# A change to a kernel

A Trainium2 kernel in Tile for eight cores. Each change is traced through the code before it is run; then its result is given, and at the end why.

## The inputs

From the reference program:

~~~python
kernel_name = 'mk_recurrent_d1_jaxref_r4_187eda'
~~~

The reference program's inputs, by name, type and shape, before any split over the cores:

~~~text
L0_attn_x: bfloat16 [2, 2048, 512]
L0_attn_norm_w: bfloat16 [512]
L0_attn_norm_b: bfloat16 [512]
L0_attn_x_proj_w: bfloat16 [256, 512]
L0_attn_dt_proj_w: bfloat16 [512, 128]
L0_attn_dt_proj_b: bfloat16 [512]
L0_attn_A_log: bfloat16 [512, 64]
L0_attn_D_param: bfloat16 [512]
L0_attn_out_proj_w: bfloat16 [512, 512]
L0_ffn_wa: bfloat16 [512, 16]
L0_ffn_rg: bfloat16 [16, 512, 256]
L0_ffn_rgb: bfloat16 [16, 256]
L0_ffn_rw1: bfloat16 [16, 512, 256]
L0_ffn_rb1: bfloat16 [16, 256]
L0_ffn_rw2: bfloat16 [16, 256, 512]
L0_ffn_rb2: bfloat16 [16, 512]
L0_ffn_sg: bfloat16 [2, 512, 256]
L0_ffn_sgb: bfloat16 [2, 256]
L0_ffn_sw1: bfloat16 [2, 512, 256]
L0_ffn_sb1: bfloat16 [2, 256]
L0_ffn_sw2: bfloat16 [2, 256, 512]
L0_ffn_sb2: bfloat16 [2, 512]
~~~

## The kernel

This version passes the check below. Parts that the changes do not touch are left out, as marked.

~~~python
from concourse import mybir
import concourse.bass as bass
from concourse.masks import make_identity
from concourse.kernels.custom_comms.mesh import tile_mesh_allgather_device, tile_mesh_alltoall_device
F32 = mybir.dt.float32
BF = mybir.dt.bfloat16
AF = mybir.ActivationFunctionType
ALU = mybir.AluOpType
RG = [list(range(8))]
EPS = 1e-5
NT = 16
NR = 4
ND = 5
E_R, E_S = 16, 2
def input_shard_spec():
    own = ("core_b", "hbm")
    return {
        "L0_attn_dt_proj_w": (own, None),
        "L0_attn_dt_proj_b": (own,),
        "L0_attn_A_log": (own, None),
    }
def kernel(tc, ins, outs):
    nc = tc.nc
    V, A, G, T, S = nc.vector, nc.scalar, nc.gpsimd, nc.tensor, nc.sync
# ... lines 25 to 31 left out
    with tc.sbuf_pool(name="const", bufs=1) as cp, \
         tc.sbuf_pool(name="work", bufs=2) as wp, \
         tc.tile_pool(name="dram", bufs=1, space=bass.MemoryType.DRAM) as dp, \
# ... lines 35 to 37 left out
        def mtile(shape, dtype=F32):
            return psM.tile(shape, dtype, tag="m", name="m")
        A.preload_act_table_set("natural_log_exp_and_others")
        ident = cp.tile([128, 128], BF, name="ident")
        make_identity(nc, ident[:])
        ones = cp.tile([1, 128], BF, name="ones")
        V.memset(ones[:], 1.0)
        al = wp.tile([128, 64], BF, name="al", bufs=1)
# ... lines 46 to 49 left out
        ae = wp.tile([128, 64], BF, name="ae", bufs=1)
        A.activation(ae[:], al[:], AF.Exp)
        hm = wp.tile([128, 2], F32, name="hm", bufs=1)
        V.tensor_reduce(hm[:], ident[:].rearrange("p (s h c) -> p h s c", s=4, h=2), axis=mybir.AxisListType.XY, op=ALU.add)
        Ast = cp.tile([128, 128], BF, name="Ast")
        for h in range(2):
            V.tensor_scalar(Ast[:, 64 * h:64 * h + 64], ae[:], hm[:, h:h + 1], -1.0, op0=ALU.mult, op1=ALU.mult)
        selq = cp.tile([64, 2, 128], BF, name="selq")
# ... lines 58 to 60 left out
        onec = cp.tile([64, 1], BF, name="onec")
        V.memset(onec[:], 1.0)
        nw = cp.tile([128, 4], BF, name="nw")
        nb = cp.tile([128, 4], BF, name="nb")
        dpar = cp.tile([128, 4], BF, name="dpar")
        for t_, k_ in ((nw, "attn_norm_w"), (nb, "attn_norm_b"), (dpar, "attn_D_param")):
            S.dma_start(out=t_[:], in_=g[k_].rearrange("(k p) -> p k", p=128))
        nwf = cp.tile([128, 4], F32, name="nwf")
        V.tensor_copy(nwf[:], nw[:])
        dparf = cp.tile([128, 4], F32, name="dparf")
        V.tensor_copy(dparf[:], dpar[:])
        wown = cp.tile([128, 128], BF, name="wown")
        bown = cp.tile([128, 128], BF, name="bown")
        wob = wp.tile([128, 2, 128], BF, name="wob", bufs=1)
        dtb = cp.tile([1, 128], BF, name="dtb")
        S.dma_start(out=wob[:, 0, :], in_=g["attn_norm_w"][bass.ds(qoff, 128)].partition_broadcast(128))
        S.dma_start(out=wob[:, 1, :], in_=g["attn_norm_b"][bass.ds(qoff, 128)].partition_broadcast(128))
        def perm(t2):
            return t2.rearrange("p (h s c) -> p s h c", h=2, s=4)
        for t_, k_ in ((wown, 0), (bown, 1)):
            V.tensor_copy(t_[:].rearrange("p (s h c) -> p s h c", s=4, h=2), perm(wob[:, k_, :]))
        S.dma_start(out=dtb[:], in_=g["attn_dt_proj_b"].unsqueeze(0))
        xpw = wp.tile([128, 2, 512], BF, name="xpw", tag="big", bufs=1)
        S.dma_start(out=xpw[:], in_=g["attn_x_proj_w"].rearrange("(a p) d -> p a d", p=128))
        wdr = cp.tile([128, 4, 128], BF, name="wdr")
        wB = cp.tile([128, 4, 64], BF, name="wB")
        wCd = cp.tile([128, 4, 2, 64], BF, name="wCd")
        wBd = cp.tile([128, 4, 2, 64], BF, name="wBd")
        wraw = wp.tile([128, 4, 256], BF, name="wraw", tag="xsT", bufs=1)
# ... lines 90 to 102 left out
        bdr = cp.tile([128, 1], F32, name="bdr")
        V.tensor_copy(bdr[:], psb[:, 0:1])
        bBn = cp.tile([128, 1], F32, name="bBn")
        bCn = cp.tile([128, 1], F32, name="bCn")
        bBbc = cp.tile([1, 64], BF, name="bBbc")
        for j, (dst, lo) in enumerate(((bBn, 128), (bCn, 192))):
# ... lines 109 to 117 left out
        dtw = wp.tile([128, 128], BF, name="dtw", bufs=1)
        S.dma_start(out=dtw[:], in_=g["attn_dt_proj_w"])
        dtwT = cp.tile([128, 128], BF, name="dtwT")
        ps = mtile([128, 128], BF)
        T.transpose(ps[:], dtw[:], ident[:])
        V.tensor_copy(dtwT[:].rearrange("p (s h c) -> p s h c", s=4, h=2), perm(ps[:]))
        dtbp = cp.tile([1, 128], BF, name="dtbp")
        V.tensor_copy(dtbp[:].rearrange("p (s h c) -> p s h c", s=4, h=2), perm(dtb[:]))
        bdD = [dp.tile([2, 64 * 4160], BF, name=f"bdD{i}") for i in range(ND)]
        XD = [dp.tile([2, 8, 17408], BF, name=f"XD{i}") for i in range(ND)]
        bcD = [dp.tile([128, 64], BF, name=f"bcD{i}") for i in range(ND)]
        zt = wp.tile([128, 512], BF, name="zt", bufs=1)
        G.memset(zt[:], 0.0)
        def zero_fill(i):
            for e in range(2):
                S.dma_start(out=XD[i][e, :, 0:16384].rearrange("g (p f) -> p g f", p=32),
                            in_=zt[0:32].unsqueeze(1).to_broadcast([32, 8, 512]))
            for h in range(2):
                S.dma_start(out=bdD[i][h, 0:64 * 4096].rearrange("(p a f) -> p a f", p=64, a=8),
                            in_=zt[0:64].unsqueeze(1).to_broadcast([64, 8, 512]))
        NB = 6
        Cw = [[cp.tile([128, 64, 32], BF, name=f"Cw{i}_{o}") for o in range(2)] for i in range(1)]
        B2s = [cp.tile([128, 128], BF, name=f"B2s{i}") for i in range(NB)]
# ... lines 141 to 145 left out
        Hb = [cp.tile([128, 2 + 4096], BF, name=f"H{i}") for i in range(2)]
        p1 = cp.tile([128, 4096], BF, name="p1")
        for i in range(2):
            G.memset(Hb[i][:, 0:2], 0.0)
        carry0 = cp.tile([128, 2, 16], BF, name="carry0")
        V.memset(carry0[:], 0.0)
        def rstd(var, n, both, nm):
            v1 = wp.tile([128, n], F32, name=nm + "v1")
            V.tensor_scalar(v1[:], var, EPS, None, op0=ALU.add)
            if both:
                rv = wp.tile([128, n], F32, name=nm + "rv")
# ... lines 157 to 159 left out
            ln = wp.tile([128, n], F32, name=nm + "ln")
            A.activation(ln[:], v1[:], AF.Ln)
            r = wp.tile([128, n], F32, name=nm + "r")
# ... lines 163 to 165 left out
        def front(i0, n):
            W = n * 128
            xt = wp.tile([128, 2, 512], BF, name="xt")
            xo = wp.tile([128, 2, 128], BF, name="xo")
# ... lines 170 to 176 left out
            st = wp.tile([128, 4, 6], F32, name="st")
            mv = wp.tile([128, 4, 2], F32, name="mv")
# ... lines 179 to 185 left out
            xso = wp.tile([128, 2, 128], BF, name="xso")
# ... lines 187 to 192 left out
            xsT = wp.tile([128, 4, 256], BF, name="xsT", bufs=1)
# ... lines 194 to 202 left out
            drT = wp.tile([128, 256], BF, name="drT", bufs=1)
# ... lines 204 to 208 left out
            Cn = wp.tile([128, 256], BF, name="Cn", bufs=3)
# ... lines 210 to 214 left out
            Bn = wp.tile([128, 2, 64], BF, name="Bn", bufs=3)
            A.activation(Bn[:, 0:n, :], ps[:, 0:W].rearrange("p (n o t) -> p n o t", n=n, o=2)[:, :, 0, :], AF.Identity, bias=bBn[:, 0:1])
            yield
            bcp = wp.tile([64, 2, 64], BF, name="bcp", bufs=1)
# ... lines 219 to 222 left out
            qs = wp.tile([64, 2], F32, name="qs", bufs=4)
# ... lines 224 to 229 left out
            rz = wp.tile([128, 2, 128], F32, name="rz", bufs=1)
            A.activation(rz[:, 0:n, :], psz[:, 0:n, :], AF.Relu)
            nz = wp.tile([128, 2, 128], F32, name="nz", bufs=1)
# ... lines 233 to 237 left out
            dt = wp.tile([128, 2, 128], BF, name="dt", bufs=1)
            V.tensor_tensor(dt[:, 0:n, :], rz[:, 0:n, :], nz[:, 0:n, :], op=ALU.add)
            dtx = wp.tile([128, 2, 128], BF, name="dtx", bufs=4)
            V.tensor_tensor(dtx[:, 0:n, :], dt[:, 0:n, :], xso[:, 0:n, :], op=ALU.mult)
            yield
            for j in range(n):
# ... lines 244 to 249 left out
                dtD = wp.tile([128, 2, 64], BF, name="dtD", bufs=3)
                A.activation(dtD[:].rearrange("p o t -> p (o t)"), psd[:], AF.Copy)
                for e in range(2):
                    S.dma_start(out=XD[i % ND][e].rearrange("g (c w) -> g c w", c=16)[:, :, 0:64],
                                in_=dtD[:, e, :])
                yield
                psd = mtile([128, 64], BF)
                T.transpose(psd[:], dtx[0:64, j, :], ident[0:64, 0:64])
                dx1 = wp.tile([128, 64], BF, name="dx1")
                A.activation(dx1[:], psd[:], AF.Copy)
                S.dma_start(out=bcD[i % ND][:], in_=dx1[:])
                yield
                psq = mtile([128, 64])
                for h in range(2):
                    for k in range(4):
                        T.matmul(psq[64 * h:64 * h + 64, :], xsT[:, k, j * 128 + 64:j * 128 + 128], wB[:, k, :], start=(k == 0), stop=False)
                    T.matmul(psq[64 * h:64 * h + 64, :], ones[:, 0:64], bBbc[:], start=False, stop=True)
                B2 = B2s[i % NB]
                for h in range(2):
                    A.activation(B2[64 * h:64 * h + 64, 64 * h:64 * h + 64], psq[64 * h:64 * h + 64, :], AF.Copy)
                fr[i] = (qs, Bn, Cn, j, B2, dtx)
                yield
        ysb_t = {}
        bd_t = {}
        cout_t = {}
        hst = {}
        def fl(t4):
            return t4[:].rearrange("p G c t -> p (G c) t")
        def mine(k):
            return fr[k // 2], 16 * (k % 2)
        def load(i):
            X = wp.tile([128, 2, 1024], BF, name="X", bufs=2)
            for e in range(2):
                S.dma_start(out=X[:, e, :], in_=XD[i % ND][e, :, 0:16384].rearrange("g (c f) -> g c f", c=16))
            bd = wp.tile([128, 64, 64], BF, name="bd", bufs=2)
            for h in range(2):
                S.dma_start(out=bd[64 * h:64 * h + 64].rearrange("p t c -> p (t c)"), in_=bdD[i % ND][h, 0:64 * 4096].rearrange("(p f) -> p f", p=64))
            bd_t[i] = bd, X
        def pre_u1(k):
            i, gh = k // 2, k % 2
            qs, Bn, Cn, j, B2, dtx = fr[i]
            bc = wp.tile([128, 2, 16, 64], BF, name="bc")
            for h in range(2):
                for Gi in range(2):
                    r0 = 64 * Gi + 32 * gh + 16 * h
                    S.dma_start(out=bc[64 * h:64 * h + 64, Gi].rearrange("p c t -> p (c t)"),
                                in_=bcD[i % ND][r0:r0 + 16, :].rearrange("c t -> (c t)").partition_broadcast(64))
            u1 = wp.tile([128, 2, 16, 64], BF, name="u1", bufs=2)
            G.tensor_tensor(fl(u1), fl(bc), Bn[:, j, :].unsqueeze(1).to_broadcast([128, 32, 64]), op=ALU.mult)
            hst.setdefault(k, {})["u1"] = u1
        def expo(k, e, jb):
            i, gh = k // 2, k % 2
            if jb == 0:
                hst.setdefault(k, {})[e] = wp.tile([128, 2, 16, 64], BF, name=f"E{e}", bufs=(1, 1, 2)[e])
            Eo = hst[k][e]
            pa = psA.tile([128, 2, 512], F32, name="pa")
            X = bd_t[i][1]
            xs_ = ((0,), (1,), (0, 1))[e]
            for n_, o in enumerate(xs_):
                for Gi in range(2):
                    r0 = 64 * Gi + 32 * gh
                    T.matmul(pa[:, Gi, :], Ast[r0:r0 + 32, :], X[r0:r0 + 32, o, jb * 512:(jb + 1) * 512],
                             start=(n_ == 0), stop=(n_ == len(xs_) - 1), tile_position=(r0, 0))
            A.activation(Eo[:, :, jb * 8:jb * 8 + 8, :].rearrange("p G c t -> p G (c t)"), pa[:], AF.Exp)
        def mcorr(k):
            d = hst[k]
            m = wp.tile([128, 2, 16, 64], BF, name="mm", bufs=1)
            V.tensor_tensor(fl(m), fl(d[1]), fl(d["u1"]), op=ALU.mult)
            corr = wp.tile([128, 2, 16], BF, name="corr")
            d["cin"] = cout_t.pop(k - 2) if k >= 2 else carry0
            V.tensor_tensor(corr[:], d[2][:, :, :, 0], d["cin"][:], op=ALU.mult)
            G.memset(d[2][:, :, :, 0], 0.0)
            d["m"], d["corr"] = m, corr
        def pvm(k, b8):
            d = hst[k]
            i, gh = k // 2, k % 2
            Gi, jb = b8 // 2, b8 % 2
            js = slice(jb * 8, jb * 8 + 8)
            cb = Gi * 32 + gh * 16 + jb * 8
            pv = psV.tile([128, 8, 64], F32, name="pv")
            T.matmul(pv[:], fr[i][4][:], bd_t[i][0][:, :, cb:cb + 8].rearrange("p t c -> p c t"), start=True, stop=False)
            T.matmul(pv[:].rearrange("p c t -> p (c t)"), ident[:], d["m"][:, Gi, js, :].rearrange("p c t -> p (c t)"), start=False, stop=False)
            T.matmul(pv[:, :, 0], ident[:], d["corr"][:, Gi, js], start=False, stop=True)
            d["pv", b8] = pv
        def scan(k, b8):
            d = hst[k]
            Gi, jb = b8 // 2, b8 % 2
            o0 = 1 + (k % 2) * 2048 + b8 * 512
            V.tensor_tensor_scan(Hb[k // 2 % 2][:, o0:o0 + 512],
                                 d[2][:, Gi, jb * 8:jb * 8 + 8, :].rearrange("p c t -> p (c t)"),
                                 d.pop(("pv", b8))[:].rearrange("p c t -> p (c t)"), initial=0.0, op0=ALU.mult, op1=ALU.add)
        def p1f(k):
            d = hst[k]
            H = Hb[k // 2 % 2]
            o0 = (k % 2) * 2048
            pk = p1[:, o0:o0 + 2048]
            V.tensor_tensor(pk, d[0][:].rearrange("p G c t -> p (G c t)"), H[:, o0:o0 + 2048], op=ALU.mult)
            V.tensor_tensor(pk.rearrange("p (G c t) -> p G c t", G=2, c=16)[:, :, :, 0], d[0][:, :, :, 0], d["cin"][:], op=ALU.mult)
            cout = wp.tile([128, 2, 16], BF, name="cout", bufs=4)
            G.tensor_copy(cout[:], H[:, 1 + o0:2049 + o0].rearrange("p (G c t) -> p G c t", G=2, c=16)[:, :, :, 63])
            cout_t[k] = cout
            hst.pop(k)
        def ccopy(i):
            qs, Bn, Cn, j, B2, dtx = fr[i]
            for o in range(2):
                for h in range(2):
                    dst = Cw[0][o][64 * h:64 * h + 64].rearrange("p (a t) m -> p a (t m)", a=4)[:, :, h:h + 15 * 34 + 1:34]
                    A.activation(dst, Cn[64 * h:64 * h + 64, j * 128 + 64 * o:j * 128 + 64 * o + 64].rearrange("p (a b) -> p a b", a=4), AF.Copy)
        def contract(i):
            qs, Bn, Cn, j, B2, dtx = fr[i]
            rd = i // 4
            if i % 4 == 0:
                ysb_t[rd] = wp.tile([128, 8, 64], BF, name="ysb", bufs=3)
            Sq = wp.tile([64, 2, 128], BF, name="Sq")
            V.tensor_scalar(Sq[:], selq[:], qs[:, j:j + 1], None, op0=ALU.mult)
            py = mtile([128, 2, 64])
            def at(base, t):
                return base.rearrange("p (gh G c t) -> p G gh c t", gh=2, G=2, c=16)[:, :, :, :, t]
            for o, src in ((1, Hb[i % 2][:, 1:4097]), (0, p1[:])):
                if o == 0:
                    for h in range(2):
                        T.matmul(py[:, 0, :], Sq[:, h, :], dtx[0:64, j, :].rearrange("p (s h c) -> p h s c", s=4, h=2)[:, h],
                                 start=(h == 0), stop=False, skip_group_check=True)
                for b in range(16):
                    for a in range(4):
# ... lines 375 to 380 left out
        LAST = 2 * NT - 1
        def cycle(k):
            if k % 2 and k >= 1 and (k + 3) // 2 < NT:
                load((k + 3) // 2)
# ... lines 385 to 417 left out
        xown = cp.tile([128, 4, 512], BF, name="xown")
        xn1 = cp.tile([128, 4, 512], BF, name="xn1")
        xn1T = cp.tile([128, 4, 512], BF, name="xn1T")
        gt = cp.tile([128, 4, 512], BF, name="gt")
        def ffn():
            for rd in range(NR):
                for bb in range(2):
                    S.dma_start(out=xown[64 * bb:64 * bb + 64, rd, :],
                                in_=xf[bass.DynSlice(bb * 2048 + rd * 512 + (pid // 2) * 128 + pid % 2, 64, 2), :])
            st = wp.tile([128, 4, 6], F32, name="st")
            mv = wp.tile([128, 4, 2], F32, name="mv")
            for j in range(4):
                V.bn_stats(st[:, j, :], xown[:, j, :])
                V.bn_aggr(mv[:, j, :], st[:, j, :])
            r = rstd(mv[:, :, 1], 4, False, "o")
            for j in range(4):
                V.tensor_scalar(xn1[:, j, :], xown[:, j, :], mv[:, j, 0:1], r[:, j:j + 1], op0=ALU.subtract, op1=ALU.mult)
                ps = mtile([128, 4, 128], BF)
                for k in range(4):
                    T.transpose(ps[:, k, :], xn1[:, j, k * 128:(k + 1) * 128], ident[:])
                V.tensor_copy(xn1T[:, :, j * 128:(j + 1) * 128], ps[:])
                yield
            wa = wp.tile([128, 4, 16], BF, name="wa", bufs=1)
            S.dma_start(out=wa[:], in_=g["ffn_wa"].rearrange("(k p) e -> p k e", p=128))
            psl = mtile([128, 4, 16])
            for j in range(4):
                for k in range(4):
                    T.matmul(psl[:, j, :], xn1T[:, k, j * 128:(j + 1) * 128], wa[:, k, :], start=(k == 0), stop=(k == 3))
            aff = wp.tile([128, 4, 16], F32, name="aff", bufs=1)
            A.activation(aff[:], psl[:], AF.Exp, scale=-1.0)
            V.tensor_scalar(aff[:], aff[:], 1.0, None, op0=ALU.add)
            V.reciprocal(aff[:], aff[:])
            yield
            iot = wp.tile([128, 16], F32, name="iot", bufs=1)
            G.iota(iot[:], pattern=[[1, 16]], base=0, channel_multiplier=0, allow_small_or_imprecise_dtypes=True)
            comb = wp.tile([128, 4, 18], BF, name="comb", bufs=1)
            V.memset(comb[:], 1.0)
            for j in range(4):
                m8 = wp.tile([128, 8], F32, name="m8")
                V.max(m8[:], aff[:, j, :])
                ssum = wp.tile([128, 1], F32, name="ssum")
                V.tensor_tensor(ssum[:], m8[:, 0:1], m8[:, 1:2], op=ALU.add)
                V.reciprocal(ssum[:], ssum[:])
                i8 = wp.tile([128, 8], mybir.dt.uint32, name="i8")
                V.max_index(i8[:], m8[:], aff[:, j, :])
                i8f = wp.tile([128, 2], F32, name="i8f")
                V.tensor_copy(i8f[:], i8[:, 0:2])
                oh = wp.tile([128, 16], F32, name="oh")
                V.tensor_scalar(oh[:], iot[:], i8f[:, 0:1], None, op0=ALU.is_equal)
                V.scalar_tensor_tensor(oh[:], iot[:], i8f[:, 1:2], oh[:], op0=ALU.is_equal, op1=ALU.add)
                V.scalar_tensor_tensor(comb[:, j, 0:16], oh[:], ssum[:, 0:1], aff[:, j, :], op0=ALU.mult, op1=ALU.mult)
                yield
            combT = cp.tile([18, 512], BF, name="combT")
            for j in range(4):
                ps = mtile([18, 128], BF)
                T.transpose(ps[:], comb[:, j, :], ident[:])
                V.tensor_copy(combT[:, j * 128:(j + 1) * 128], ps[:])
            cD = dp.tile([18, 512], BF, name="cD")
            S.dma_start(out=cD[:], in_=combT[:])
            gbt = cp.tile([128, 18, 2], F32, name="gbt")
            b1t = cp.tile([128, 18, 2], F32, name="b1t")
            gbr = wp.tile([36, 128], BF, name="gbr", bufs=1)
            b1r = wp.tile([36, 128], BF, name="b1r", bufs=1)
            for t_, dst, rn, sn in ((gbr, gbt, "ffn_rgb", "ffn_sgb"), (b1r, b1t, "ffn_rb1", "ffn_sb1")):
                S.dma_start(out=t_[0:32, :], in_=g[rn].rearrange("e (a f) -> (e a) f", a=2))
                S.dma_start(out=t_[32:36, :], in_=g[sn].rearrange("e (a f) -> (e a) f", a=2))
                ps = mtile([128, 36], BF)
                T.transpose(ps[:], t_[:], ident[0:36, 0:36])
                V.tensor_copy(dst[:].rearrange("p e a -> p (e a)"), ps[:])
            b2 = cp.tile([18, 512], BF, name="b2")
            S.dma_start(out=b2[0:16, :], in_=g["ffn_rb2"])
            S.dma_start(out=b2[16:18, :], in_=g["ffn_sb2"])
            acc = cp.tile([128, 4, 512], F32, name="acc")
            for j in range(4):
                po = mtile([128, 512])
                T.matmul(po[:], combT[:, j * 128:(j + 1) * 128], b2[:], start=True, stop=False)
                T.matmul(po[:], ident[:], xn1[:, j, :], start=False, stop=True)
                V.tensor_copy(acc[:, j, :], po[:])
                yield
            ffs.update(gbt=gbt, b1t=b1t, acc=acc, cD=cD)
        ffs = {}
        def ffn_phase(es):
            gbt, b1t, acc, cD = ffs["gbt"], ffs["b1t"], ffs["acc"], ffs["cD"]
            ne = len(es)
            yh = wp.tile([128, 2, 3, 2, 512], BF, name="yh", tag="big", bufs=1)
            yall, h1all = yh[:, 0], yh[:, 1]
            w2all = wp.tile([128, 3, 2, 512], BF, name="w2all", bufs=1)
            cbc = wp.tile([128, 3, 512], BF, name="cbc", bufs=1)
            nr = len([e for e in es if e < 16])
            S.dma_start(out=cbc[:, 0:nr, :].rearrange("p e t -> p (e t)"), in_=cD[es[0]:es[0] + nr, :].rearrange("e t -> (e t)").partition_broadcast(128))
            for n_, e in enumerate(es):
                rg, r1, r2, ee = (g["ffn_rg"], g["ffn_rw1"], g["ffn_rw2"], e) if e < 16 else (g["ffn_sg"], g["ffn_sw1"], g["ffn_sw2"], e - 16)
                wg = wp.tile([128, 4, 256], BF, name="wg")
                w1 = wp.tile([128, 4, 256], BF, name="w1")
                S.dma_start(out=wg[:], in_=rg[ee].rearrange("(k p) f -> p k f", p=128))
                S.dma_start(out=w1[:], in_=r1[ee].rearrange("(k p) f -> p k f", p=128))
                S.dma_start(out=w2all[:, n_], in_=r2[ee].rearrange("(a p) d -> p a d", p=128))
                for w_, b_, d_ in ((wg, gbt, yall), (w1, b1t, h1all)):
                    for a in range(2):
                        pg = mtile([128, 512])
                        for k in range(4):
                            T.matmul(pg[:], w_[:, k, a * 128:(a + 1) * 128], xn1T[:, k, :], start=(k == 0), stop=(k == 3))
                        A.activation(d_[:, n_, a, :], pg[:], AF.Identity, bias=b_[:, e, a:a + 1])
                        yield
            yf = yall[:, 0:ne].rearrange("p e a t -> p (e a t)")
            gi_ = A.activation(yf, yf, AF.Gelu)
            A.preload_act_table_set("natural_log_exp_and_others")
            yield
            V.tensor_tensor(yf, yf, h1all[:, 0:ne].rearrange("p e a t -> p (e a t)"), op=ALU.mult)
            for n_ in range(nr):
                for a in range(2):
                    G.tensor_tensor(yall[:, n_, a, :], yall[:, n_, a, :], cbc[:, n_, :], op=ALU.mult)
            yield
            for j in range(4):
                po = mtile([128, 512])
                for n_ in range(ne):
                    for a in range(2):
                        T.matmul(po[:], yall[:, n_, a, j * 128:(j + 1) * 128], w2all[:, n_, a, :], start=(n_ == 0 and a == 0), stop=(n_ == ne - 1 and a == 1))
                V.tensor_tensor(acc[:, j, :], acc[:, j, :], po[:], op=ALU.add)
                yield
        def ffn_gate():
            acc = ffs["acc"]
            for j in range(4):
                ex = wp.tile([128, 512], F32, name="ex", bufs=1)
                A.activation(ex[:], acc[:, j, :], AF.Exp, scale=-1.0)
                V.tensor_scalar(ex[:], ex[:], 1.0, None, op0=ALU.add)
                V.reciprocal(ex[:], ex[:])
                V.tensor_tensor(gt[:, j, :], acc[:, j, :], ex[:], op=ALU.mult)
                yield
        WoTp = cp.tile([128, 4, 512], BF, name="WoTp")
        WoTD = cp.tile([128, 4, 512], BF, name="WoTD")
        def prep_out():
            wo = wp.tile([128, 4, 512], BF, name="wo", tag="big", bufs=1)
            S.dma_start(out=wo[:], in_=g["attn_out_proj_w"].rearrange("(a p) d -> p a d", p=128))
            for k in range(4):
                ps = mtile([128, 4, 128], BF)
                for a in range(4):
                    T.transpose(ps[:, a, :], wo[:, a, k * 128:(k + 1) * 128], ident[:])
                V.tensor_scalar(WoTD[:, k, :], ps[:].rearrange("p a o -> p (a o)"), dparf[:, k:k + 1], None, op0=ALU.mult)
                yield
            for qp in range(2):
                for h in range(2):
                    ps = mtile([128, 4, 128], BF)
                    for a in range(4):
                        for q2 in range(2):
                            d0 = (2 * qp + q2) * 128 + h * 64
                            T.transpose(ps[64 * q2:64 * q2 + 64, a, :], wo[:, a, d0:d0 + 64], ident[:])
                    V.tensor_copy(WoTp[:, qp * 2 + h, :], ps[:].rearrange("p a o -> p (a o)"))
                    yield
        def finish(rd):
            ys = ysb_t.pop(rd)
            yr = wp.tile([128, 8, 64], BF, name="yr")
            tile_mesh_alltoall_device(tc, yr[:], ys[:], replica_groups=RG)
            for _ in range(8):
                yield
            yT = wp.tile([128, 4, 128], BF, name="yT")
            ps = mtile([128, 4, 128], BF)
            for rp in range(4):
                T.transpose(ps[:, rp, :], yr[:, 2 * rp:2 * rp + 2, :].rearrange("p r c -> p (r c)"), ident[:])
            V.tensor_copy(yT[:], ps[:])
            yield
            po = mtile([128, 512])
            for k in range(4):
                T.matmul(po[:], xn1T[:, k, rd * 128:(rd + 1) * 128], WoTD[:, k, :], start=(k == 0), stop=False, skip_group_check=True)
            for bb in range(2):
                for qp in range(2):
                    for h in range(2):
                        lhs = yT[:, bb * 2 + qp, :].rearrange("p (t h) -> p h t", h=2)[:, h, :]
                        T.matmul(po[64 * bb:64 * bb + 64, :], lhs, WoTp[:, qp * 2 + h, :], start=False, stop=(qp == 1 and h == 1), skip_group_check=True)
            yield
            sg = wp.tile([128, 512], F32, name="sg", bufs=1)
            V.tensor_tensor(sg[:], po[:], gt[:, rd, :], op=ALU.mult)
            res = wp.tile([128, 512], BF, name="res")
            V.tensor_tensor(res[:], sg[:], xown[:, rd, :], op=ALU.add)
            allr = wp.tile([128, 8, 512], BF, name="allr", tag="big", bufs=1)
            tile_mesh_allgather_device(tc, allr[:], res[:], "R p f -> S p R f", replica_groups=RG)
# ... lines 594 to 596 left out
        def back():
            yield from ffn()
            yield from prep_out()
            for k in range(6):
                yield from ffn_phase(list(range(3 * k, 3 * k + 3)))
            yield from ffn_gate()
            for rd in range(NR):
                while done[0] < 8 * rd + 8:
                    yield
                yield from finish(rd)
        def fronts():
            for i0 in range(2, NT, 2):
                if i0 < ND:
                    for i in range(i0, min(i0 + 2, ND)):
                        zero_fill(i)
                yield from front(i0, 2)
                while done[0] < 2 * i0 - 4:
                    yield
        done = [-1]
        fq, bq = fronts(), back()
        def slot():
            next(fq, None)
            next(bq, None)
        def need(i):
            while i < NT and i not in fr:
                next(fq)
        f0 = front(0, 1)
        next(f0)
        zero_fill(0)
        for _ in f0:
# ... lines 627 to 630 left out
        for _ in f1:
# ... lines 632 to 654 left out
~~~

## The check

Each version is built for the chip and then run in the instruction-level simulator with its race detector on. The run must end, and the outputs must be finite and agree with the reference within bounds. A version can fail by a data race, a semaphore race, a deadlock, NaN or inf, wrong values, a read of memory that it has not written, or a refusal by the build. The simulator fills memory that was never written with NaN and refuses most reads of bytes that still belong to an earlier tile. Tile gives a tile its slot at its first write; tiles of one tag take their slots in the order in which the code first writes them, while other ready work may be reordered; a deadlock over slots is found when the kernel is built.

## Change 1, to the kernel above

~~~diff
--- before.py
+++ after.py
@@ -271,7 +271,6 @@
                 yield
         ysb_t = {}
         bd_t = {}
-        cout_t = {}
         hst = {}
         def fl(t4):
             return t4[:].rearrange("p G c t -> p (G c) t")
@@ -316,9 +315,13 @@
             m = wp.tile([128, 2, 16, 64], BF, name="mm", bufs=1)
             V.tensor_tensor(fl(m), fl(d[1]), fl(d["u1"]), op=ALU.mult)
             corr = wp.tile([128, 2, 16], BF, name="corr")
-            d["cin"] = cout_t.pop(k - 2) if k >= 2 else carry0
-            V.tensor_tensor(corr[:], d[2][:, :, :, 0], d["cin"][:], op=ALU.mult)
-            G.memset(d[2][:, :, :, 0], 0.0)
+            if k >= 2:
+                o0 = 1 + (k % 2) * 2048
+                d["cin"] = Hb[(k // 2 - 1) % 2][:, o0:o0 + 2048].rearrange("p (G c t) -> p G c t", G=2, c=16)[:, :, :, 63]
+            else:
+                d["cin"] = carry0[:]
+            V.tensor_tensor(corr[:], d[2][:, :, :, 0], d["cin"], op=ALU.mult)
+            V.memset(d[2][:, :, :, 0], 0.0)
             d["m"], d["corr"] = m, corr
         def pvm(k, b8):
             d = hst[k]
@@ -344,10 +347,7 @@
             o0 = (k % 2) * 2048
             pk = p1[:, o0:o0 + 2048]
             V.tensor_tensor(pk, d[0][:].rearrange("p G c t -> p (G c t)"), H[:, o0:o0 + 2048], op=ALU.mult)
-            V.tensor_tensor(pk.rearrange("p (G c t) -> p G c t", G=2, c=16)[:, :, :, 0], d[0][:, :, :, 0], d["cin"][:], op=ALU.mult)
-            cout = wp.tile([128, 2, 16], BF, name="cout", bufs=4)
-            G.tensor_copy(cout[:], H[:, 1 + o0:2049 + o0].rearrange("p (G c t) -> p G c t", G=2, c=16)[:, :, :, 63])
-            cout_t[k] = cout
+            V.tensor_tensor(pk.rearrange("p (G c t) -> p G c t", G=2, c=16)[:, :, :, 0], d[0][:, :, :, 0], d["cin"], op=ALU.mult)
             hst.pop(k)
         def ccopy(i):
             qs, Bn, Cn, j, B2, dtx = fr[i]
@@ -435,7 +435,7 @@
                 ps = mtile([128, 4, 128], BF)
                 for k in range(4):
                     T.transpose(ps[:, k, :], xn1[:, j, k * 128:(k + 1) * 128], ident[:])
-                V.tensor_copy(xn1T[:, :, j * 128:(j + 1) * 128], ps[:])
+                A.activation(xn1T[:, :, j * 128:(j + 1) * 128], ps[:], AF.Copy)
                 yield
             wa = wp.tile([128, 4, 16], BF, name="wa", bufs=1)
             S.dma_start(out=wa[:], in_=g["ffn_wa"].rearrange("(k p) e -> p k e", p=128))
@@ -448,34 +448,54 @@
             V.tensor_scalar(aff[:], aff[:], 1.0, None, op0=ALU.add)
             V.reciprocal(aff[:], aff[:])
             yield
-            iot = wp.tile([128, 16], F32, name="iot", bufs=1)
-            G.iota(iot[:], pattern=[[1, 16]], base=0, channel_multiplier=0, allow_small_or_imprecise_dtypes=True)
             comb = wp.tile([128, 4, 18], BF, name="comb", bufs=1)
             V.memset(comb[:], 1.0)
+            oh = wp.tile([128, 2, 4, 16], BF, name="oh", bufs=1)
+            ohs = wp.tile([128, 4, 16], BF, name="ohs", bufs=1)
             for j in range(4):
                 m8 = wp.tile([128, 8], F32, name="m8")
                 V.max(m8[:], aff[:, j, :])
                 ssum = wp.tile([128, 1], F32, name="ssum")
                 V.tensor_tensor(ssum[:], m8[:, 0:1], m8[:, 1:2], op=ALU.add)
                 V.reciprocal(ssum[:], ssum[:])
+                V.tensor_scalar(c12[:, j, :], m8[:, 0:2], ssum[:, 0:1], None, op0=ALU.mult)
                 i8 = wp.tile([128, 8], mybir.dt.uint32, name="i8")
                 V.max_index(i8[:], m8[:], aff[:, j, :])
                 i8f = wp.tile([128, 2], F32, name="i8f")
                 V.tensor_copy(i8f[:], i8[:, 0:2])
-                oh = wp.tile([128, 16], F32, name="oh")
-                V.tensor_scalar(oh[:], iot[:], i8f[:, 0:1], None, op0=ALU.is_equal)
-                V.scalar_tensor_tensor(oh[:], iot[:], i8f[:, 1:2], oh[:], op0=ALU.is_equal, op1=ALU.add)
-                V.scalar_tensor_tensor(comb[:, j, 0:16], oh[:], ssum[:, 0:1], aff[:, j, :], op0=ALU.mult, op1=ALU.mult)
-                yield
-            combT = cp.tile([18, 512], BF, name="combT")
+                for o in range(2):
+                    V.tensor_scalar(oh[:, o, j, :], iot[:], i8f[:, o:o + 1], None, op0=ALU.is_equal)
+                V.tensor_scalar(comb[:, j, 0:16], oh[:, 0, j, :], c12[:, j, 0:1], None, op0=ALU.mult)
+                V.scalar_tensor_tensor(comb[:, j, 0:16], oh[:, 1, j, :], c12[:, j, 1:2], comb[:, j, 0:16], op0=ALU.mult, op1=ALU.add)
+                yield
+            V.tensor_tensor(ohs[:], oh[:, 0], oh[:, 1], op=ALU.add)
+            psp = mtile([128, 5, 16])
+            for j in range(4):
+                for jj in range(j + 1):
+                    T.matmul(psp[:, j, :], (tri if jj == j else ones128)[:], ohs[:, jj, :], start=(jj == 0), stop=(jj == j))
+            for jj in range(4):
+                T.matmul(psp[:, 4, :], ones128[:], ohs[:, jj, :], start=(jj == 0), stop=(jj == 3))
+            base = wp.tile([128, 5, 16], F32, name="base", bufs=1)
+            V.tensor_copy(base[:], psp[:])
+            V.tensor_tensor(base[:, 0:4, :], base[:, 0:4, :], iot512[:].unsqueeze(1).to_broadcast([128, 4, 16]), op=ALU.add)
+            yield
+            dstf = wp.tile([128, 2, 4], F32, name="dstf", bufs=1)
+            for o in range(2):
+                sel = wp.tile([128, 4, 16], F32, name="sel")
+                V.tensor_tensor(sel[:], oh[:, o], base[:, 0:4, :], op=ALU.mult)
+                V.tensor_reduce(dstf[:, o, :], sel[:], axis=mybir.AxisListType.X, op=ALU.add)
+            V.tensor_copy(dsti[:], dstf[:])
+            cntf = wp.tile([128, 1], F32, name="cntf", bufs=1)
+            V.tensor_reduce(cntf[:], base[:, 4, :], axis=mybir.AxisListType.X, op=ALU.max)
+            V.tensor_copy(cnti[:], cntf[:])
+            for j in range(4):
+                scatter(j)
+                yield
             for j in range(4):
                 ps = mtile([18, 128], BF)
                 T.transpose(ps[:], comb[:, j, :], ident[:])
-                V.tensor_copy(combT[:, j * 128:(j + 1) * 128], ps[:])
-            cD = dp.tile([18, 512], BF, name="cD")
-            S.dma_start(out=cD[:], in_=combT[:])
-            gbt = cp.tile([128, 18, 2], F32, name="gbt")
-            b1t = cp.tile([128, 18, 2], F32, name="b1t")
+                A.activation(combT[:, j * 128:(j + 1) * 128], ps[:], AF.Copy)
+                yield
             gbr = wp.tile([36, 128], BF, name="gbr", bufs=1)
             b1r = wp.tile([36, 128], BF, name="b1r", bufs=1)
             for t_, dst, rn, sn in ((gbr, gbt, "ffn_rgb", "ffn_sgb"), (b1r, b1t, "ffn_rb1", "ffn_sb1")):
@@ -483,65 +503,177 @@
                 S.dma_start(out=t_[32:36, :], in_=g[sn].rearrange("e (a f) -> (e a) f", a=2))
                 ps = mtile([128, 36], BF)
                 T.transpose(ps[:], t_[:], ident[0:36, 0:36])
-                V.tensor_copy(dst[:].rearrange("p e a -> p (e a)"), ps[:])
-            b2 = cp.tile([18, 512], BF, name="b2")
+                A.activation(dst[:].rearrange("p e a -> p (e a)"), ps[:], AF.Copy)
             S.dma_start(out=b2[0:16, :], in_=g["ffn_rb2"])
             S.dma_start(out=b2[16:18, :], in_=g["ffn_sb2"])
-            acc = cp.tile([128, 4, 512], F32, name="acc")
+            yield
+        CAP = 512
+        def scatter(j):
+            for o in range(2):
+                G.indirect_dma_start(out=Xd[:, :], out_offset=bass.IndirectOffsetOnAxis(ap=dsti[:, o, j:j + 1], axis=0),
+                                     in_=xn1[:, j, :], in_offset=None)
+        def zero_rows(lo, n):
+            for ee in range(0, 16, 4):
+                S.dma_start(out=Xd[ee * CAP:(ee + 4) * CAP, :].rearrange("(e r) d -> r e d", e=4)[lo:lo + n],
+                            in_=zt[:].unsqueeze(1).to_broadcast([128, 4, 512]))
+        Xd = dp.tile([16 * CAP, 512], BF, name="Xd")
+        Od = dp.tile([16 * CAP, 512], BF, name="Od")
+        iot = cp.tile([128, 16], F32, name="iot")
+        G.iota(iot[:], pattern=[[1, 16]], base=0, channel_multiplier=0, allow_small_or_imprecise_dtypes=True)
+        iot512 = cp.tile([128, 16], F32, name="iot512")
+        G.iota(iot512[:], pattern=[[CAP, 16]], base=0, channel_multiplier=0, allow_small_or_imprecise_dtypes=True)
+        ones128 = cp.tile([128, 128], BF, name="ones128")
+        V.memset(ones128[:], 1.0)
+        tri = cp.tile([128, 128], BF, name="tri")
+        G.affine_select(out=tri[:], in_=ones128[:], pattern=[[1, 128]], compare_op=ALU.is_gt, fill=0.0, base=0, channel_multiplier=-1)
+        c12 = cp.tile([128, 4, 2], F32, name="c12")
+        dsti = cp.tile([128, 2, 4], mybir.dt.uint32, name="dsti")
+        cnti = cp.tile([128, 1], mybir.dt.uint32, name="cnti")
+        combT = cp.tile([18, 512], BF, name="combT")
+        gbt = cp.tile([128, 18, 2], F32, name="gbt")
+        b1t = cp.tile([128, 18, 2], F32, name="b1t")
+        b2 = cp.tile([18, 512], BF, name="b2")
+        acc = cp.tile([128, 4, 512], F32, name="acc")
+        def wload(e):
+            rg, r1, ee = (g["ffn_rg"], g["ffn_rw1"], e) if e < 16 else (g["ffn_sg"], g["ffn_sw1"], e - 16)
+            wg = wp.tile([128, 4, 256], BF, name="wg")
+            w1 = wp.tile([128, 4, 256], BF, name="w1")
+            S.dma_start(out=wg[:], in_=rg[ee].rearrange("(k p) f -> p k f", p=128))
+            S.dma_start(out=w1[:], in_=r1[ee].rearrange("(k p) f -> p k f", p=128))
+            return wg, w1
+        def w2load(e):
+            r2, ee = (g["ffn_rw2"], e) if e < 16 else (g["ffn_sw2"], e - 16)
+            w2 = wp.tile([128, 2, 512], BF, name="w2", bufs=3)
+            S.dma_start(out=w2[:], in_=r2[ee].rearrange("(a p) d -> p a d", p=128))
+            return w2
+        def xload(e, ch):
+            xe = wp.tile([128, 512], BF, name="xe")
+            S.dma_start(out=xe[:], in_=Xd[e * CAP + ch * 128:e * CAP + ch * 128 + 128, :])
+            return xe
+        def pre_routed(e, ws, xe, gp, hp):
+            xeT = wp.tile([128, 4, 128], BF, name="xeT")
+            ps = mtile([128, 4, 128], BF)
+            for k in range(4):
+                T.transpose(ps[:, k, :], xe[:, k * 128:(k + 1) * 128], ident[:])
+            A.activation(xeT[:], ps[:], AF.Copy)
+            yield
+            for w_, b_, d_ in ((ws[0], gbt, gp), (ws[1], b1t, hp)):
+                pg = mtile([128, 2, 128])
+                for a in range(2):
+                    for k in range(4):
+                        T.matmul(pg[:, a, :], w_[:, k, a * 128:(a + 1) * 128], xeT[:, k, :], start=(k == 0), stop=(k == 3))
+                for a in range(2):
+                    A.activation(d_[:, a, :], pg[:, a, :], AF.Identity, bias=b_[:, e, a:a + 1])
+                yield
+        def pre_shared(e, ws, gp, hp):
+            for w_, b_, d_ in ((ws[0], gbt, gp), (ws[1], b1t, hp)):
+                for a in range(2):
+                    pg = mtile([128, 512])
+                    for k in range(4):
+                        T.matmul(pg[:], w_[:, k, a * 128:(a + 1) * 128], xn1T[:, k, :], start=(k == 0), stop=(k == 3))
+                    A.activation(d_[:, a, :], pg[:], AF.Identity, bias=b_[:, e, a:a + 1])
+                    yield
+        def out_routed(e, ch, y, w2):
+            po = mtile([128, 512])
+            for a in range(2):
+                T.matmul(po[:], y[:, a, :], w2[:, a, :], start=(a == 0), stop=(a == 1))
+            ob = wp.tile([128, 512], BF, name="ob")
+            A.activation(ob[:], po[:], AF.Copy)
+            S.dma_start(out=Od[e * CAP + ch * 128:e * CAP + ch * 128 + 128, :], in_=ob[:])
+            yield
+        def moe():
+            ws = wload(16)
+            for ph in range(2):
+                es = [16, 17, 0, 1, 2, 3] if ph == 0 else list(range(4, 16))
+                yh = wp.tile([128, 2, 3072], BF, name="yh", tag="big", bufs=1)
+                view = {}
+                off = 0
+                for e in es:
+                    n = 1024 if e >= 16 else 256
+                    view[e] = [yh[:, q, off:off + n].rearrange("p (a t) -> p a t", a=2) for q in range(2)]
+                    off += n
+                xe = xload(es[0], 0) if es[0] < 16 else None
+                for n_, e in enumerate(es):
+                    nxt = es[n_ + 1] if n_ + 1 < len(es) else (4 if ph == 0 else None)
+                    wn = wload(nxt) if nxt is not None else None
+                    xn = xload(nxt, 0) if nxt is not None and nxt < 16 and n_ + 1 < len(es) else None
+                    if e >= 16:
+                        yield from pre_shared(e, ws, *view[e])
+                    else:
+                        yield from pre_routed(e, ws, xe, *view[e])
+                    ws, xe = wn, xn
+                A.activation(yh[:, 0, :], yh[:, 0, :], AF.Gelu)
+                if ph == 1:
+                    overflow()
+                A.preload_act_table_set("natural_log_exp_and_others")
+                w2n = w2load(es[0])
+                w2s = []
+                for n_, e in enumerate(es):
+                    gp, hp = view[e]
+                    G.tensor_tensor(gp, gp, hp, op=ALU.mult)
+                    if n_ == 0:
+                        yield
+                        yield
+                    w2, w2n = w2n, (w2load(es[n_ + 1]) if n_ + 1 < len(es) else None)
+                    if e >= 16:
+                        w2s.append(w2)
+                        if e == 17:
+                            yield
+                            for j in range(4):
+                                for hf in range(2):
+                                    cs = slice(hf * 256, hf * 256 + 256)
+                                    ts = slice(j * 128, j * 128 + 128)
+                                    po = mtile([128, 256])
+                                    T.matmul(po[:], ident[:], xn1[:, j, cs], start=True, stop=False)
+                                    T.matmul(po[:], combT[:, ts], b2[:, cs], start=False, stop=False)
+                                    for q in range(2):
+                                        for a in range(2):
+                                            T.matmul(po[:], view[16 + q][0][:, a, ts], w2s[q][:, a, cs], start=False, stop=(q == 1 and a == 1))
+                                    A.activation(acc[:, j, cs], po[:], AF.Copy)
+                                    yield
+                    else:
+                        yield from out_routed(e, 0, gp, w2)
+        def overflow():
+            cnt = nc.values_load(cnti[0:1, 0:1], min_val=0, max_val=512)
+            with tc.If(cnt > 128):
+                for ch in range(1, CAP // 128):
+                    zero_rows(ch * 128, 128)
+                for j in range(4):
+                    scatter(j)
+                for ch in range(1, CAP // 128):
+                    for e in range(16):
+                        yo = wp.tile([128, 2, 2, 128], BF, name="yo", bufs=1)
+                        for _ in pre_routed(e, wload(e), xload(e, ch), yo[:, 0], yo[:, 1]):
+                            pass
+                        A.activation(yo[:, 0], yo[:, 0], AF.Gelu)
+                        V.tensor_tensor(yo[:, 0], yo[:, 0], yo[:, 1], op=ALU.mult)
+                        for _ in out_routed(e, ch, yo[:, 0], w2load(e)):
+                            pass
+        def ffn_gate():
+            gts = []
+            def gather(j):
+                gs = []
+                for o in range(2):
+                    gg = wp.tile([128, 512], BF, name=f"gg{o}")
+                    G.indirect_dma_start(out=gg[:], out_offset=None, in_=Od[:, :],
+                                         in_offset=bass.IndirectOffsetOnAxis(ap=dsti[:, o, j:j + 1], axis=0))
+                    gs.append(gg)
+                gts.append(gs)
+            gather(0)
+            gather(1)
+            for _ in range(5):
+                yield
             for j in range(4):
-                po = mtile([128, 512])
-                T.matmul(po[:], combT[:, j * 128:(j + 1) * 128], b2[:], start=True, stop=False)
-                T.matmul(po[:], ident[:], xn1[:, j, :], start=False, stop=True)
-                V.tensor_copy(acc[:, j, :], po[:])
-                yield
-            ffs.update(gbt=gbt, b1t=b1t, acc=acc, cD=cD)
-        ffs = {}
-        def ffn_phase(es):
-            gbt, b1t, acc, cD = ffs["gbt"], ffs["b1t"], ffs["acc"], ffs["cD"]
-            ne = len(es)
-            yh = wp.tile([128, 2, 3, 2, 512], BF, name="yh", tag="big", bufs=1)
-            yall, h1all = yh[:, 0], yh[:, 1]
-            w2all = wp.tile([128, 3, 2, 512], BF, name="w2all", bufs=1)
-            cbc = wp.tile([128, 3, 512], BF, name="cbc", bufs=1)
-            nr = len([e for e in es if e < 16])
-            S.dma_start(out=cbc[:, 0:nr, :].rearrange("p e t -> p (e t)"), in_=cD[es[0]:es[0] + nr, :].rearrange("e t -> (e t)").partition_broadcast(128))
-            for n_, e in enumerate(es):
-                rg, r1, r2, ee = (g["ffn_rg"], g["ffn_rw1"], g["ffn_rw2"], e) if e < 16 else (g["ffn_sg"], g["ffn_sw1"], g["ffn_sw2"], e - 16)
-                wg = wp.tile([128, 4, 256], BF, name="wg")
-                w1 = wp.tile([128, 4, 256], BF, name="w1")
-                S.dma_start(out=wg[:], in_=rg[ee].rearrange("(k p) f -> p k f", p=128))
-                S.dma_start(out=w1[:], in_=r1[ee].rearrange("(k p) f -> p k f", p=128))
-                S.dma_start(out=w2all[:, n_], in_=r2[ee].rearrange("(a p) d -> p a d", p=128))
-                for w_, b_, d_ in ((wg, gbt, yall), (w1, b1t, h1all)):
-                    for a in range(2):
-                        pg = mtile([128, 512])
-                        for k in range(4):
-                            T.matmul(pg[:], w_[:, k, a * 128:(a + 1) * 128], xn1T[:, k, :], start=(k == 0), stop=(k == 3))
-                        A.activation(d_[:, n_, a, :], pg[:], AF.Identity, bias=b_[:, e, a:a + 1])
-                        yield
-            yf = yall[:, 0:ne].rearrange("p e a t -> p (e a t)")
-            gi_ = A.activation(yf, yf, AF.Gelu)
-            A.preload_act_table_set("natural_log_exp_and_others")
-            yield
-            V.tensor_tensor(yf, yf, h1all[:, 0:ne].rearrange("p e a t -> p (e a t)"), op=ALU.mult)
-            for n_ in range(nr):
-                for a in range(2):
-                    G.tensor_tensor(yall[:, n_, a, :], yall[:, n_, a, :], cbc[:, n_, :], op=ALU.mult)
-            yield
-            for j in range(4):
-                po = mtile([128, 512])
-                for n_ in range(ne):
-                    for a in range(2):
-                        T.matmul(po[:], yall[:, n_, a, j * 128:(j + 1) * 128], w2all[:, n_, a, :], start=(n_ == 0 and a == 0), stop=(n_ == ne - 1 and a == 1))
-                V.tensor_tensor(acc[:, j, :], acc[:, j, :], po[:], op=ALU.add)
-                yield
-        def ffn_gate():
-            acc = ffs["acc"]
-            for j in range(4):
+                for o in range(2):
+                    V.scalar_tensor_tensor(acc[:, j, :], gts[j][o][:], c12[:, j, o:o + 1], acc[:, j, :], op0=ALU.mult, op1=ALU.add)
+                if j + 2 < 4:
+                    gather(j + 2)
+                yield
                 ex = wp.tile([128, 512], F32, name="ex", bufs=1)
                 A.activation(ex[:], acc[:, j, :], AF.Exp, scale=-1.0)
-                V.tensor_scalar(ex[:], ex[:], 1.0, None, op0=ALU.add)
-                V.reciprocal(ex[:], ex[:])
+                A.activation(ex[:], ex[:], AF.Ln, bias=1.0)
+                A.activation(ex[:], ex[:], AF.Exp, scale=-1.0)
+                yield
                 V.tensor_tensor(gt[:, j, :], acc[:, j, :], ex[:], op=ALU.mult)
                 yield
         WoTp = cp.tile([128, 4, 512], BF, name="WoTp")
@@ -585,7 +717,7 @@
                         lhs = yT[:, bb * 2 + qp, :].rearrange("p (t h) -> p h t", h=2)[:, h, :]
                         T.matmul(po[64 * bb:64 * bb + 64, :], lhs, WoTp[:, qp * 2 + h, :], start=False, stop=(qp == 1 and h == 1), skip_group_check=True)
             yield
-            sg = wp.tile([128, 512], F32, name="sg", bufs=1)
+            sg = wp.tile([128, 512], F32, name="sg", tag="ex", bufs=1)
             V.tensor_tensor(sg[:], po[:], gt[:, rd, :], op=ALU.mult)
             res = wp.tile([128, 512], BF, name="res")
             V.tensor_tensor(res[:], sg[:], xown[:, rd, :], op=ALU.add)
@@ -595,10 +727,10 @@
                 S.dma_start(out=out[bb, rd * 512:(rd + 1) * 512, :].rearrange("(tt t o) d -> t tt o d", t=64, o=2),
                             in_=allr[64 * bb:64 * bb + 64].rearrange("p (tt o) d -> p tt o d", o=2))
         def back():
+            zero_rows(0, 128)
             yield from ffn()
             yield from prep_out()
-            for k in range(6):
-                yield from ffn_phase(list(range(3 * k, 3 * k + 3)))
+            yield from moe()
             yield from ffn_gate()
             for rd in range(NR):
                 while done[0] < 8 * rd + 8:
~~~

### Trace

1. Hunks in order.
- `cout_t` goes; `mcorr` and `p1f` take `d["cin"]` as a strided view of `Hb`; the column memset moves from G to V.
- `xn1T` is evacuated by A.
- `ffn` builds bf16 one-hots `oh`, `ohs`, weights `c12`, prefix counts `psp`, row indices `dsti`, a count `cnti`, and scatters rows to DRAM `Xd`.
- New constants `iot512`, `ones128`, `tri`; `iot`, `combT`, `gbt`, `b1t`, `b2`, `acc` are hoisted.
- `ffn_phase` becomes `moe` (tags `wg`, `w1`, `w2`, `xe`, `xeT`, `ob`, `big`, `m`) plus a conditional `overflow`.
- `ffn_gate` gathers from `Od` and forms the sigmoid with Exp, Ln, Exp. `sg` joins tag `ex`. `back` begins with `zero_rows(0, 128)`.

2. Carry positions. The old copy read `H[:, 1 + o0:2049 + o0]`, column 63, with `H = Hb[k // 2 % 2]`. The new view for k=2 has o0=1 and `Hb[0]`, as scan(0) wrote; k=3 has o0=2049, `Hb[0]`; k=31 has i=15, `Hb[14 % 2]`, o0=2049, end 4097 of 4098. Same bytes, shape [128,2,16]; for k<2 `carry0[:]` has that shape.

3. Can the live view be overwritten before `p1f(k)` reads it? For k=4 it lies in `Hb[1]`, and the next writer there is scan(6). `cycle` is partly left out, but in the passing code `cout_t.pop(k - 2)` in mcorr(6) needed p1f(4) to have run in code order. Scan(6) consumes the `pv` made from mcorr(6)'s `m` and `corr`. Thus p1f(4) precedes scan(6), and Tile's tracked WAR dependency holds it. The same pop shows p1f(k-2), which reads H, called before mcorr(k). Closed. Memset after the product is also a tracked WAR on `d[2]`.

4. Names. `ffn` and `moe` are generators; `iot`, `tri`, `c12`, `dsti`, `Xd` are assigned in the body before `fq, bq = fronts(), back()`. No closure runs earlier. `oh` is local, with one [128,2,4,16] tile.

5. Routing arithmetic. `affine_select` keeps ones where m − p > 0, so `tri[p,m]` is a strict upper triangle; as lhsT it yields the count of earlier tokens in the block. j=0 uses only `tri`; j=2 uses `ones128` for jj=0,1 and `tri` for 2; j=3 ends with stop at jj=3. Row 4 gives totals.
Five groups share one bank, 80 fp32 = 320 bytes. Does a later start damage an earlier group? The Trainium skill's "PSUM — Partial Sum Buffer" says first_mm clears bits, not data; each group has finished before the next starts. Intact.
`base` reaches at most 15·512+511 = 8191, exact in fp32; the reduction output is F32. `dsti` is a whole number. Count 4 is untouched by `iot512` because the add covers `0:4`.

6. Weights. `c12 = m8·ssum`; the comb sum has one zero term, so it equals the old product. `comb[:, j, 16:18]` stays 1.0 from the memset, which gives the shared biases through `combT` and `b2`.

7. Scatter. Each call writes 128 rows from `xn1[:, j, :]`. Repeated indices? Within one o every token has a distinct rank in its expert, so rows are unique. Skill page "DMA: Bandwidth & Descriptors" demands unique rows and says same-queue DMAs are unordered. The ordering comes from Tile: each call names `Xd[:, :]`, so zeroing, eight scatters and the `xload` reads are successive WAW and RAW dependencies. `zero_rows` covers rows 0..127 of experts ee..ee+3, ee=0,4,8,12: every row that ch=0 reads is written.

8. moe, first phase. es = 16,17,0..3; offsets 0,1024,2048,2304,2560,2816, end 3072. Second: 12·256=3072. `yh` is 12288 bytes, as before. `wload(16)`, then each trip loads the next before use: two live in two slots. At e=17 `xload(0,0)` fills `xe`; at e=3 weights for 4 are loaded and `xn` is None; phase 1 then calls `xload(4,0)`. At e=15 nothing is loaded.
`w2` bufs=3: 16, 17 and 0 are live; the fourth load, for 1, comes after the shared matmuls in the code. No cycle of slots.

9. Operands. `pre_routed` transposes 128×128 bf16 into bf16 PSUM, A copies to SBUF. `pg` [128,2,128] is 1 KiB, groups a=0 then a=1 in sequence. The shared `po` is [128,256], one group of ident, combT, and four w2 matmuls. G touches only SBUF (`gp`, `hp`). All legal. `out_routed` writes all 128 rows per expert to `Od`.

10. Gather. If max count ≤128, every index falls in `Od` rows 0..127, all written. If greater, `overflow` zeroes ch 1..3, scatters again, and writes `Od` for 16 experts × 3 chunks. Is a stale Xd row possible? The second scatter follows zeroing through the same `Xd` dependency. `cnt` is within 0..512. The branch's tiles reuse `wg`, `w1`, `xe`, `xeT`, `w2`, `ob`, `m`, whose `moe` holders are all consumed: at e=15 `wn` and `xn` are None, and `w2load(es[0])` comes after `overflow()`. An `m` tile held by `front` across a yield could matter; that code and the psM count are left out, so nothing can be drawn.

11. Activation tables. Gelu is followed by `overflow` and then `A.preload_act_table_set(...)`. Branch functions are Copy, Identity and Gelu; the skill's "ScalarE: Activation LUTs" says cheap functions are in every set, and that one set holds exp and ln. In `ffn_gate`, exp(−ln(1+exp(−a))) is the sigmoid; `bias=1.0` is an immediate in form. `gg0`, `gg1` have two slots, and gather(2) follows the reads of j=0. `sg` after `ex` in one slot is in code order.

12. Space. Added bytes: w2 6144, xe 2048, xeT 2048, ob 2048, gg 4096, yo 1024, oh/ohs/base/sel about 1200, constants about 600: about 19200. Removed: cbc 3072, w2all 6144, sg 2048, cout 256: about 11500. Growth is near 7.7 KB. The printed large tiles come to about 204 KB after the change against about 212,800 bytes; small and left-out tiles (in `front`, and any staging of collectives) are not all visible, so the total cannot be formed. This remains a risk rather than a finding.

13. Weighing. No certain fault was found. The riskiest new access is the late read of `Hb` as `d["cin"]`, closed by the order that `cout_t.pop(k - 2)` proves. The remaining doubts are SBUF space and the conditional block. The forecast is that the version will pass.

Verdict before the run: it passes the check (chance of passing: 72 in 100).

### Result

The version passed the check.

## Why change 1 passed

A near version produced NaN or inf:

~~~text
concourse.bass_interp.WorkerFailure: Worker process crashed during simulation: 1 (exit code 1), 2 (exit code 1), 3 (exit code 1), 4 (exit code 1), 5 (exit code 1), 6 (exit code 1), 7 (exit code 1), 8 (exit code 1)
Worker 1 raised bass_rust.NonfiniteError: Xd_302 has 25600 nan elements, 39.0625%
(The other workers' errors are in this exception's `raised`, and on stderr.)
~~~

From that version to this one:

~~~diff
--- before.py
+++ after.py
@@ -490,7 +490,5 @@
             V.tensor_copy(cnti[:], cntf[:])
             for j in range(4):
-                for o in range(2):
-                    G.indirect_dma_start(out=Xd[:, :], out_offset=bass.IndirectOffsetOnAxis(ap=dsti[:, o, j:j + 1], axis=0),
-                                         in_=xn1[:, j, :], in_offset=None)
+                scatter(j)
                 yield
             for j in range(4):
@@ -511,4 +509,12 @@
             yield
         CAP = 512
+        def scatter(j):
+            for o in range(2):
+                G.indirect_dma_start(out=Xd[:, :], out_offset=bass.IndirectOffsetOnAxis(ap=dsti[:, o, j:j + 1], axis=0),
+                                     in_=xn1[:, j, :], in_offset=None)
+        def zero_rows(lo, n):
+            for ee in range(0, 16, 4):
+                S.dma_start(out=Xd[ee * CAP:(ee + 4) * CAP, :].rearrange("(e r) d -> r e d", e=4)[lo:lo + n],
+                            in_=zt[:].unsqueeze(1).to_broadcast([128, 4, 512]))
         Xd = dp.tile([16 * CAP, 512], BF, name="Xd")
         Od = dp.tile([16 * CAP, 512], BF, name="Od")
@@ -632,4 +638,8 @@
             with tc.If(cnt > 128):
                 for ch in range(1, CAP // 128):
+                    zero_rows(ch * 128, 128)
+                for j in range(4):
+                    scatter(j)
+                for ch in range(1, CAP // 128):
                     for e in range(16):
                         yo = wp.tile([128, 2, 2, 128], BF, name="yo", bufs=1)
@@ -718,4 +728,5 @@
                             in_=allr[64 * bb:64 * bb + 64].rearrange("p (tt o) d -> p tt o d", o=2))
         def back():
+            zero_rows(0, 128)
             yield from ffn()
             yield from prep_out()
~~~

The place most easily broken is the padding of the dispatch buffer. `scatter(j)` writes only the rows named by `dsti`, but `xload` always reads 128 rows of an expert. The rule comes from the checker: DRAM never written holds NaN.

The near version's message shows it. `Xd_302` had 25600 NaN elements at 39.0625%, so the access covered 65536 elements, which is one 128 × 512 block; 25600 is 50 rows of 512, leaving 78 filled by the scatter. That the access was a chunk 0 load is likely; the message does not name it.

The lines that differ are `zero_rows(0, 128)` in `back` and, under `tc.If(cnt > 128)`, the zeroing of chunks 1 to 3 followed by a repeated scatter. Per call, `for ee in range(0, 16, 4)` covers all 16 experts from `zt`, which is memset to 0. The first call stands before `yield from ffn()`, so Tile's dependency on `Xd` orders zeroes, then scatters, then loads. In the branch the late zeroing erases rows that the first scatter placed there; the second `scatter(j)` loop puts them back.

Pad results reach `Od`, but `dsti` never gathers them. Whether any core took the branch is not printed.

On a chip. No chip run of this version is shown, and a pass in the simulator leaves that open.

The trace in hindsight. The forecast was right. Step 7 decided it: `zero_rows` writes rows 0..127 of all 16 experts, so chunk 0 has no unwritten row; step 10 closes the branch by zeroing and scattering again. Step 13 ranked the late `Hb` read as the riskiest access; the near version's run points to `Xd` instead, a risk that step 7 had already closed.

Step 12 left space open. The pass settles that the build found room. Step 10's doubt about an `m` tile held by `front` rests on left-out lines; the build found no slot deadlock. Step 3 drew the call order from the old `cout_t.pop(k - 2)`, since `cycle` is partly left out.

To carry over. When a change scatters a data-dependent number of rows into a buffer and then loads fixed-size blocks from it, check that each row of every block is written beforehand, and that zeroing placed after a scatter is followed by another scatter.
